# A change to a kernel

A Trainium2 kernel in raw Bass. Each change is traced through the code before it is run; then its result is given, and at the end why.

## The inputs

From the reference program:

~~~python
kernel_name = 'mk_adj_preln_d1_adj_r2_7eca2c'
_drawn_inputs = setup_inputs
def setup_inputs(seed: int=0):
    np.random.seed(seed)
    _w = jnp.asarray
    def _rec_inputs():
        import jax
        import jax.numpy as jnp
        _gk = jax.random.key(seed)
        x = -0.0002928 + 1 * jax.random.normal(jax.random.fold_in(_gk, 1), (8, 1024, 256), jnp.float32)
        _a = jax.random.bernoulli(jax.random.fold_in(_gk, 2), 0.00390625, (1024, 1024))
        _af = _a.astype(jnp.float32)
        adj = _af
        return (x, adj)
    x, adj = _rec_inputs()
    def _L0_gnn_setup():
        import jax, jax.numpy as jnp
        import numpy as np
        B, N, D, H = (4, 1024, 256, 8)
        HD = D // H
        key = jax.random.key(seed)
        ks = jax.random.split(key, 10)
        x = jax.random.normal(ks[0], (B, N, D), dtype=jnp.float32)
        adj = (jax.random.uniform(ks[1], (N, N)) < 0.1).astype(jnp.float32)
        s = 1.0 / np.sqrt(D)
        Wq = jax.random.normal(ks[2], (D, D), dtype=jnp.float32) * s
        Wk = jax.random.normal(ks[3], (D, D), dtype=jnp.float32) * s
        Wv = jax.random.normal(ks[4], (D, D), dtype=jnp.float32) * s
        Wo = jax.random.normal(ks[5], (D, D), dtype=jnp.float32) * s
        bq = jnp.zeros((D,), jnp.float32)
        bk = jnp.zeros((D,), jnp.float32)
        bv = jnp.zeros((D,), jnp.float32)
        bo = jnp.zeros((D,), jnp.float32)
        return {'x': x, 'adj': adj, 'Wq': Wq, 'bq': bq, 'Wk': Wk, 'bk': bk, 'Wv': Wv, 'bv': bv, 'Wo': Wo, 'bo': bo}
    _L0_gnn_all = _L0_gnn_setup()
    _L0_gnn_in = {k: v for k, v in _L0_gnn_all.items() if k in ('Wq', 'bq', 'Wk', 'bk', 'Wv', 'bv', 'Wo', 'bo')}
    del _L0_gnn_all
    return {'x': x, 'adj': adj, 'L0_gnn_Wq': _L0_gnn_in['Wq'], 'L0_gnn_bq': _L0_gnn_in['bq'], 'L0_gnn_Wk': _L0_gnn_in['Wk'], 'L0_gnn_bk': _L0_gnn_in['bk'], 'L0_gnn_Wv': _L0_gnn_in['Wv'], 'L0_gnn_bv': _L0_gnn_in['bv'], 'L0_gnn_Wo': _L0_gnn_in['Wo'], 'L0_gnn_bo': _L0_gnn_in['bo']}
def setup_inputs(seed=0):
    import zlib
    import numpy as np
    out = dict(_drawn_inputs(seed))
    spreads = {'L0_gnn_bq': (0.0, 0.664),
     'L0_gnn_bk': (0.0, 0.8),
     'L0_gnn_bv': (0.0, 0.1),
     'L0_gnn_bo': (0.0, 0.1)}
    factors = {}
    for name, (base, spread) in spreads.items():
        noise = np.random.default_rng([zlib.crc32(name.encode()), seed]).standard_normal(out[name].shape)
        drawn = base * np.exp(spread * noise) if base else spread * noise
        out[name] = jnp.asarray(drawn.astype(out[name].dtype))
    for name, factor in factors.items():
        out[name] = (out[name] * factor).astype(out[name].dtype)
    return out
~~~

## The kernel

This version passes the check below. Lines that stand in the diff are not repeated here, as marked.

~~~python
from contextlib import ExitStack
import concourse.bass as bass
from concourse import mybir
F32 = mybir.dt.float32
F32R = mybir.dt.float32r
ALU = mybir.AluOpType
ACT = mybir.ActivationFunctionType
P = 128
DMA = 16
def graph_attention(nc, x, adj, Wq, bq, Wk, bk, Wv, bv, Wo, bo, out):
    B, N, D = x.shape
    HD = 32
    HG = P // HD
    G = D // P
    TILES = N // P
    QH = 512
    HALVES = N // QH
    QT = QH // P
    CHUNKS = G * HALVES
    CU = HG * QT
    U = CHUNKS * CU
    QUARTERS = N // 256
    AHEAD = 5
    RING = 8
    HEADS = U // QT
    SCALE = -float(HD) ** -0.5
    REP = 2 * HG * DMA
    PREP = [("q", 1, (1, 3), 0), ("s", 3, (5,), -1), ("k", (1, 0), (7, 9), 0), ("o", (1, 0), (11, 12), -1),
            ("k", (1, 1), (13, 15), 0), ("q", 2, (17, 19), 0), ("s", 0, (21,), 0), ("o", (1, 1), (22, 23), -1),
            ("v", (1, 0), (24, 25), 0), ("q", 3, (27, 29), 0), ("v", (1, 1), (31, 33), 0),
            ("h", 0, (34,), 1), ("h", 1, (35,), 1), ("s", 1, (36,), 0), ("h", 2, (37,), 1), ("h", 3, (38,), 1),
# ... lines 32 to 39 stand in the diff
                  ("q", 2): 7, ("q", 3): 8},
           "s": {c: c + 1 for c in range(CHUNKS)},
           "v": {(0, 0): 1, (0, 1): 2, (1, 0): 3, (1, 1): 4},
           "o": {(0, 0): 1, (0, 1): 2, (1, 0): 3, (1, 1): 4}}
    OPERANDS_FOR_CHUNK = [3, 4, 7, 8]
    def nth(b, what, arg):
        if what in "qk":
            return 8 * b + NTH["qk"][(what, arg)]
        return 4 * b + NTH[what][arg]
    def prep_at(s, first, last):
        return [(w, a, n, at.index(s), len(at)) for w, a, at, n in PREP
                if s in at and not (first and n < 0 or last and n > 0)]
    def prep_out_at(s, first, last):
        return [(w, a, n) for w, a, n, i, count in prep_at(s - 1, first, last) if i == count - 1]
    AFTER = [(w, a) for w, a, _, n in PREP if n < 0]
    def wait_for(eng, semaphore, count, apart=False):
        if isinstance(count, int) and count <= 0:
            return
        eng.wait_ge(semaphore, count)
        if apart:
            eng.sem_inc(wait_passed, 1)
    with ExitStack() as ctx:
        def sb(name, shape, dt=F32):
            return ctx.enter_context(nc.sbuf_tensor(name, shape, dt))
        def ps(name, shape):
            return ctx.enter_context(nc.psum_tensor(name, shape, F32))
        def sem(name):
            return ctx.enter_context(nc.semaphore(name))
        mask = sb("mask", [P, TILES, N])
        k4 = [sb(f"k4_{g}", [P, HG, N], F32R) for g in range(G)]
        q4 = [sb(f"q4_{i}", [P, HG, QH], F32R) for i in range(2)]
        split = sb("split", [P, 2, QH], F32R)
        v_sb = [sb(f"v_{g}", [P, TILES, P]) for g in range(G)]
        ring = sb("ring", [P, RING, N])
        probs_t = sb("probs_t", [P, 2, TILES, QH])
        parts_sb = sb("parts_sb", [P, HG, QH])
        adder = sb("adder", [P, HD])
        xh = sb("xh", [P, QUARTERS, 2, D])
        h_t = sb("h_t", [P, G, N])
        attn_t = sb("attn_t", [P, HALVES + 1, QH])
        res = sb("res", [P, 2, 2, D])
        wq_sb, wk_sb, wv_sb, wo_sb = (sb(n, [P, G, D]) for n in ("wq_sb", "wk_sb", "wv_sb", "wo_sb"))
        bq_sb, bk_sb = sb("bq_sb", [P, G]), sb("bk_sb", [P, G])
        bv_sb, bo_sb = sb("bv_sb", [P, D]), sb("bo_sb", [P, D])
        ident = sb("ident", [P, P])
        rowmin, rowsum, rowinv = (sb(n, [P, RING]) for n in ("rowmin", "rowsum", "rowinv"))
        stats = sb("stats", [P, QUARTERS, 2, 6])
        moments = sb("moments", [P, QUARTERS, 2, 2])
        var_eps, rstd = (sb(n, [P, QUARTERS, 2]) for n in ("var_eps", "rstd"))
        minus_half = sb("minus_half", [P, 2])
        scores = [ps(f"scores_{i}", [P, N]) for i in range(2)]
# ... lines 91 to 96 stand in the diff
        x_loaded = [sem(f"x_loaded_{i}") for i in range(QUARTERS)]
        res_loaded = [sem(f"res_loaded_{i}") for i in range(2)]
        y_stored = [sem(f"y_stored_{i}") for i in range(2)]
        ident_zeroed, ident_ready = sem("ident_zeroed"), sem("ident_ready")
        adder_ready = sem("adder_ready")
        half_ready, mask_ready, wq_scaled = sem("half_ready"), sem("mask_ready"), sem("wq_scaled")
        bn_done, aggr_done, var_ready, rstd_ready = (sem(n) for n in ("bn_done", "aggr_done", "var_ready", "rstd_ready"))
        xn_ready = sem("xn_ready")
        product = {"h": sem("h_product"), "qk": sem("qk_product"), "v": sem("v_product"), "o": sem("o_product"),
                   "s": sem("s_product")}
# ... lines 107 to 112 stand in the diff
        exp_ready = sem("exp_ready")
        inv_ready = sem("inv_ready")
        probs_ready = sem("probs_ready")
        block_ready = [sem(f"block_ready_{i}") for i in range(2)]
        block_taken = [sem(f"block_taken_{i}") for i in range(2)]
        half_used = [sem(f"half_used_{i}") for i in range(2)]
        parts_taken = sem("parts_taken")
        attn_ready = sem("attn_ready")
        wait_passed = sem("wait_passed")
        def unit(u):
# ... lines 123 to 128 stand in the diff
                ts = eng.tensor_scalar(xh[:, q, t, :], xh[:, q, t, :], moments[:, q, t, 0:1], rstd[:, q, t:t + 1],
                                       ALU.subtract, ALU.mult)
            ts.then_inc(xn_ready, 1)
# ... lines 132 to 151 stand in the diff
            def load_res(b, half):
                for p in range(2):
                    wait_for(sp, y_stored[p], DMA * (2 * b + half), apart=True)
                    sp.dma_start(res[:, p, :, :], quarter_view(x, b, 2 * half + p)).then_inc(res_loaded[p], DMA)
            def store_y(b, half, p):
                wait_for(sp, y_ready, nth(b, "o", (half, p)), apart=True)
# ... lines 158 to 171 stand in the diff
                    for q in range(QUARTERS):
                        load_x(b + 1, q)
                spread(b, "k", (1, 0))
                if not first:
                    store_y(b - 1, 1, 0)
                spread(b, "k", (1, 1))
                spread(b, "q", 2)
                if not first:
                    store_y(b - 1, 1, 1)
                load_res(b, 0)
                spread(b, "q", 3)
                if not last:
                    spread(b + 1, "k", (0, 0))
                    spread(b + 1, "k", (0, 1))
                    spread(b + 1, "q", 0)
                store_y(b, 0, 0)
                store_y(b, 0, 1)
                load_res(b, 1)
            batch(0, first=True)
            with sp.Fori(1, B - 1) as b:
                batch(b)
            batch(B - 1, last=True)
            store_y(B - 1, 1, 0)
            store_y(B - 1, 1, 1)
            for p in range(2):
# ... lines 197 to 233 stand in the diff
            def prep_bank_free(b, what, arg):
                free = {"h": h_ready, "q": split_ready, "k": split_ready, "v": v_ready, "o": y_ready,
                        "s": attn_ready}[what]
                wait_for(pe, free, nth(b, what, arg))
# ... lines 238 to 244 stand in the diff
                                   k4[g][:, j, n * QH:(n + 1) * QH], start=True, stop=True)
                mm.then_inc(scores_ready, 1)
            def transposes(b, u):
                wait_for(pe, probs_ready, U * b + u + 1)
                for i in (1, 0):
                    wait_for(pe, block_taken[i], U * b + u)
                    for t in range(QT):
                        at = (i * QT + t) * P
                        mm = pe.transpose(block_t[i][:, t * P:(t + 1) * P], ring[:, u % RING, at:at + P], ident[:, :])
                    mm.then_inc(block_ready[i], 1)
            def attend(b, n, i):
                g, half, j, _ = unit(QT * n)
                wait_for(pe, block_taken[i], U * b + QT * (n + 1))
                if i == 0:
                    wait_for(pe, v_ready, nth(b, "v", (g, 1)))
                    wait_for(pe, parts_taken, HEADS * b + n)
                for t in range(QT):
                    mm = pe.matmul(parts[t * HD:(t + 1) * HD, :], v_sb[g][:, i * QT + t, j * HD:(j + 1) * HD],
                                   probs_t[:, j % 2, i * QT + t, :], start=(i == 0), stop=(i == 1))
# ... lines 264 to 278 stand in the diff
                score(0, u)
            def batch(b, first=False, last=False):
                before = (0, *FIRST[-1]) if first else (b - 1, "o", (0, 1))
                for s in range(U):
                    if s + AHEAD < U:
                        score(b, s + AHEAD)
                    elif not last:
                        score(b + 1, s + AHEAD - U)
                    transposes(b, s)
                    if s % QT in (0, 2):
                        if s >= QT:
                            attend(b, s // QT - 1, s % QT // 2)
                        elif not first:
                            attend(b - 1, HEADS - 1, s % QT // 2)
                    for what, arg, n, i, count in prep_at(s, first, last):
                        if i == 0:
                            prep_bank_free(*before)
                        prep_product(b + n, what, arg, i, count)
                        before = b + n, what, arg
            batch(0, first=True)
            with pe.Fori(1, B - 1) as b:
                batch(b)
            batch(B - 1, last=True)
            attend(B - 1, HEADS - 1, 0)
            attend(B - 1, HEADS - 1, 1)
            before = (B - 1, "o", (0, 1))
            for what, arg in AFTER:
                prep_bank_free(*before)
                prep_product(B - 1, what, arg)
                before = B - 1, what, arg
        @block.vector
        def _(dve):
            def norm_step(b, q, step):
                if step < 2:
                    if step == 0:
                        wait_for(dve, x_loaded[q], DMA * (b + 1))
                    bn = dve.bn_stats(stats[:, q, step, :], xh[:, q, step, :])
                    if step == 1:
                        bn.then_inc(bn_done, 1)
                elif step == 2:
                    wait_for(dve, bn_done, nth(b, "h", q), apart=True)
                    for t in range(2):
                        aggr = dve.bn_aggr(moments[:, q, t, :], stats[:, q, t, :])
                    aggr.then_inc(aggr_done, 1)
# ... lines 323 to 335 stand in the diff
                    wait_for(dve, product["v"], nth(b, what, arg))
# ... lines 337 to 352 stand in the diff
                dve.tensor_tensor_reduce(ring[:, slot, :], scores[u % 2][:, :], mask[:, half * QT + qt, :], 1.0, 3.4e38,
                                         ALU.add, ALU.min, rowmin[:, slot:slot + 1]).then_inc(masked_ready, 1)
            def invert_sum(b, u):
                wait_for(dve, exp_ready, U * b + u + 1)
                slot = u % RING
                dve.reciprocal(rowinv[:, slot:slot + 1], rowsum[:, slot:slot + 1]).then_inc(inv_ready, 1)
            def take_block(b, u):
                g, half, j, qt = unit(u)
                wait_for(dve, block_ready[0], U * b + u + 1)
                if u % QT == 0:
                    wait_for(dve, half_used[0], HEADS * b + u // QT - 1)
                dve.tensor_copy(probs_t[:, j % 2, 0:QT, qt * P:(qt + 1) * P],
                                block_t[0][:, :].rearrange("p (t n) -> p t n", n=P)).then_inc(block_taken[0], 1)
            for q in range(QUARTERS):
                for step in range(4):
                    norm_step(0, q, step)
                if q > 0:
                    normalise_x(dve, 0, q - 1)
            normalise_x(dve, 0, QUARTERS - 1)
            dve.wait_ge(wq_loaded, DMA)
            dve.wait_ge(biases_loaded, 4 * DMA)
# ... lines 374 to 381 stand in the diff
                invert_sum(0, u)
            def batch(b, first=False, last=False):
                for s in range(U):
                    busy = prep_out_at(s, first, last)
                    for what, arg, n in busy:
                        if what in "vo":
                            prep_out(b + n, what, arg)
                    if s + AHEAD < U:
                        mask_and_min(b, s + AHEAD)
                    elif not last:
                        mask_and_min(b + 1, s + AHEAD - U)
                    take_block(b, s)
                    if s + AHEAD - 1 < U:
                        invert_sum(b, s + AHEAD - 1)
                    elif not last:
                        invert_sum(b + 1, s + AHEAD - 1 - U)
                    for what, arg, n in busy:
                        if what in "qk":
                            prep_out(b + n, what, arg)
                    if not last:
                        for q, steps in enumerate(NORM):
                            if s in steps:
                                norm_step(b + 1, q, steps.index(s))
            batch(0, first=True)
            with dve.Fori(1, B - 1) as b:
                batch(b)
            batch(B - 1, last=True)
            for what, arg in AFTER:
# ... lines 410 to 429 stand in the diff
                act.activation(ring[:, slot, :], ring[:, slot, :], ACT.Exp, bias=rowmin[:, slot:slot + 1], scale=-1.0,
                               accum_out=rowsum[:, slot:slot + 1]).then_inc(exp_ready, 1)
            def take_block(b, u):
                g, half, j, qt = unit(u)
                wait_for(act, block_ready[1], U * b + u + 1)
                if u % QT == 0:
                    wait_for(act, half_used[1], HEADS * b + u // QT - 1)
                act.copy(probs_t[:, j % 2, QT:TILES, qt * P:(qt + 1) * P],
                         block_t[1][:, :].rearrange("p (t n) -> p t n", n=P)).then_inc(block_taken[1], 1)
            def take_parts(b, n):
                wait_for(act, half_used[1], HEADS * b + n + 1)
# ... lines 441 to 453 stand in the diff
                for s in range(U):
                    for what, arg, n in prep_out_at(s, first, last):
                        prep_out(b + n, what, arg)
                    if s % QT == QT - 1:
                        if s >= QT:
                            take_parts(b, s // QT - 1)
                        elif not first:
                            take_parts(b - 1, HEADS - 1)
                    take_block(b, s)
                    if s + AHEAD < U:
                        exponential(b, s + AHEAD)
                    elif not last:
                        exponential(b + 1, s + AHEAD - U)
            batch(0, first=True)
            with act.Fori(1, B - 1) as b:
                batch(b)
            batch(B - 1, last=True)
            take_parts(B - 1, HEADS - 1)
            for what, arg in AFTER:
                prep_out(B - 1, what, arg)
        @block.gpsimd
        def _(pool):
            def root(b, q):
                wait_for(pool, var_ready, nth(b, "h", q))
                pool.tensor_tensor(rstd[:, q, :], var_eps[:, q, :], minus_half[:, :], ALU.pow).then_inc(rstd_ready, 1)
            def divide(b, u):
                wait_for(pool, inv_ready, U * b + u + 1, apart=True)
                slot = u % RING
                pool.tensor_scalar(ring[:, slot, :], ring[:, slot, :], rowinv[:, slot:slot + 1], 1.0,
                                   ALU.mult, ALU.mult).then_inc(probs_ready, 1)
            def bias_res(b, half):
                for p in range(2):
# ... lines 486 to 494 stand in the diff
            pool.affine_select(out=ident[:, :], in_=ident[:, :], compare_op=ALU.not_equal, fill=1.0, base=0,
                               pattern=[[-1, P]], channel_multiplier=1).then_inc(ident_ready, 1)
            pool.wait_ge(ident_ready, 1)
            for t in range(HG):
                add = pool.tensor_copy(adder[t * HD:(t + 1) * HD, :], ident[t * HD:(t + 1) * HD, t * HD:(t + 1) * HD])
            add.then_inc(adder_ready, 1)
            pool.wait_ge(adder_ready, 1)
            pool.wait_ge(half_ready, 1)
            for q in range(QUARTERS):
                root(0, q)
            for i in range(TILES):
                pool.wait_ge(adj_loaded[i], DMA)
                pool.tensor_scalar(mask[:, i, :], mask[:, i, :], -1.0, -1e9, ALU.add, ALU.mult).then_inc(mask_ready, 1)
            pool.wait_ge(biases_loaded, 4 * DMA)
            def batch(b, first=False, last=False):
                for u in range(U):
                    divide(b, u)
                    for q, steps in enumerate(NORM):
                        if u == steps[-1] + AHEAD - 1 and not last:
                            root(b + 1, q)
                            normalise_x(pool, b + 1, q)
                    if u == QT and not first:
                        bias_res(b - 1, 1)
                    if u == 2 * CU:
                        bias_res(b, 0)
            batch(0, first=True)
            with pool.Fori(1, B - 1) as b:
                batch(b)
            batch(B - 1, last=True)
            bias_res(B - 1, 1)
_INS = ["x", "adj", "L0_gnn_Wq", "L0_gnn_bq", "L0_gnn_Wk", "L0_gnn_bk", "L0_gnn_Wv", "L0_gnn_bv", "L0_gnn_Wo", "L0_gnn_bo"]
def kernel(**inputs):
    import numpy as _np
    import concourse.bacc as _bacc
    from concourse import mybir as _mybir
    from concourse.bass_utils import run_bass_kernel_spmd as _run
    nc = _bacc.Bacc("TRN2", target_bir_lowering=False, num_devices=1)
    arrays, args = {}, []
    for name in _INS:
        a = _np.ascontiguousarray(inputs[name])
        arrays[f"in_{name}_dram"] = a
        args.append(nc.dram_tensor(f"in_{name}_dram", a.shape, _mybir.dt.from_np(a.dtype), kind="ExternalInput").ap())
    shape = arrays["in_x_dram"].shape
    args.append(nc.dram_tensor("out_0_dram", shape, _mybir.dt.float32, kind="ExternalOutput").ap())
    graph_attention(nc, *args)
    r = _run(nc, [arrays], core_ids=[0])
    return r.results[0]["out_0_dram"]
~~~

## The check

Each version is built for the chip and then run in the instruction-level simulator with its race detector on. The run must end, and the outputs must be finite and agree with the reference within bounds. A version can fail by a data race, a semaphore race, a deadlock, NaN or inf, wrong values, a read of memory that it has not written, or a refusal by the build. The simulator fills memory that was never written with NaN and refuses most reads of bytes that still belong to an earlier tile.

## Change 1, to the kernel above

~~~diff
--- before.py
+++ after.py
@@ -32,8 +32,9 @@
             ("k", (0, 0), (39, 40), 1), ("v", (0, 0), (42, 43), 1), ("k", (0, 1), (44, 45), 1),
             ("v", (0, 1), (47, 48), 1), ("q", 0, (49, 51), 1), ("s", 2, (53,), 0), ("o", (0, 0), (55, 57), 0),
             ("o", (0, 1), (59, 61), 0)]
-    FIRST = [("h", 0), ("h", 1), ("h", 2), ("h", 3), ("k", (0, 0)), ("k", (0, 1)),
-             ("v", (0, 0)), ("v", (0, 1)), ("q", 0)]
+    FIRST = [("h", 0), ("h", 1), ("h", 2), ("h", 3), ("k", (0, 0)), ("k", (0, 1)), ("q", 0),
+             ("v", (0, 0)), ("v", (0, 1))]
+    FIRST_SPLIT = {("k", (0, 0)): RING - 3, ("k", (0, 1)): RING - 2, ("q", 0): RING - 1}
     NORM = [(11, 13, 14, 15), (17, 18, 19, 21), (22, 23, 25, 27), (28, 29, 31, 32)]
     NTH = {"h": {q: q + 1 for q in range(QUARTERS)},
            "qk": {("k", (0, 0)): 1, ("k", (0, 1)): 2, ("q", 0): 3, ("q", 1): 4, ("k", (1, 0)): 5, ("k", (1, 1)): 6,
@@ -91,6 +92,7 @@
         block_t = [ps(f"block_t_{i}", [P, QT * P]) for i in range(2)]
         parts = ps("parts", [P, QH])
         prep = ps("prep", [P, QH])
+        first_banks = [prep, block_t[0], block_t[1], parts]
         adj_loaded = [sem(f"adj_loaded_{i}") for i in range(TILES)]
         wk_loaded, wq_loaded, wv_loaded, wo_loaded = (sem(f"w{n}_loaded") for n in "kqvo")
         biases_loaded = sem("biases_loaded")
@@ -107,6 +109,7 @@
         h_ready, hi_ready, split_ready, v_ready, y_ready = (
             sem(n) for n in ("h_ready", "hi_ready", "split_ready", "v_ready", "y_ready"))
         spread_done = sem("spread_done")
+        first_spread = [sem(f"first_spread_{j}") for j in range(HG)]
         res_biased = sem("res_biased")
         scores_ready = sem("scores_ready")
         masked_ready = sem("masked_ready")
@@ -123,6 +126,14 @@
             return u // (HALVES * CU), u // CU % HALVES, u // QT % HG, u % QT
         def quarter_view(t, b, q):
             return t[b, q * 256:(q + 1) * 256, :].rearrange("(t p) d -> p t d", p=P)
+        def is_first(b, what, arg):
+            return isinstance(b, int) and b == 0 and (what, arg) in FIRST_SPLIT
+        def split_for(b, what, arg):
+            if is_first(b, what, arg):
+                return ring[:, FIRST_SPLIT[(what, arg)], :].rearrange("p (t n) -> p t n", n=QH).bitcast(F32R)
+            return split[:, :, :]
+        def spreads_before(b, what, arg):
+            return REP * (nth(b, what, arg) - 1 - len(FIRST_SPLIT))
         def normalise_x(eng, b, q):
             wait_for(eng, rstd_ready, nth(b, "h", q), apart=True)
             for t in range(2):
@@ -132,20 +143,22 @@
         block = ctx.enter_context(nc.Block())
         @block.sync
         def _(sp):
+            def spread_head(b, what, arg, j, done):
+                rows = split_for(b, what, arg)[j * HD:(j + 1) * HD, :, :].bitcast(F32)
+                for r in range(2):
+                    if what == "k":
+                        dst = k4[arg[0]][r * 2 * HD:(r + 1) * 2 * HD, j, arg[1] * QH:(arg[1] + 1) * QH]
+                        src = rows[:, r, :].unsqueeze(1).broadcast_to([HD, 2, QH])
+                    else:
+                        dst = q4[arg % 2][r * 2 * HD:(r + 1) * 2 * HD, j, :]
+                        src = rows
+                    sp.dma_start(dst.bitcast(F32), src).then_inc(done, DMA)
             def spread(b, what, arg):
                 wait_for(sp, split_ready, nth(b, what, arg), apart=True)
                 back = CU * (arg - 1) if what == "q" else HALVES * CU * (arg[0] - 1)
                 wait_for(sp, scores_ready, U * b + back, apart=True)
                 for j in range(HG):
-                    rows = split[j * HD:(j + 1) * HD, :, :].bitcast(F32)
-                    for r in range(2):
-                        if what == "k":
-                            dst = k4[arg[0]][r * 2 * HD:(r + 1) * 2 * HD, j, arg[1] * QH:(arg[1] + 1) * QH]
-                            src = rows[:, r, :].unsqueeze(1).broadcast_to([HD, 2, QH])
-                        else:
-                            dst = q4[arg % 2][r * 2 * HD:(r + 1) * 2 * HD, j, :]
-                            src = rows
-                        sp.dma_start(dst.bitcast(F32), src).then_inc(spread_done, DMA)
+                    spread_head(b, what, arg, j, spread_done)
             def load_x(b, q):
                 wait_for(sp, product["h"], nth(b - 1, "h", q), apart=True)
                 sp.dma_start(xh[:, q, :, :], quarter_view(x, b, q)).then_inc(x_loaded[q], DMA)
@@ -158,14 +171,25 @@
                 sp.dma_start(quarter_view(out, b, 2 * half + p), res[:, p, :, :]).then_inc(y_stored[p], DMA)
             for q in range(QUARTERS):
                 load_x(0, q)
+            def load_weights(w, t, loaded):
+                sp.dma_start(t[:, :, :], w.rearrange("(c p) n -> p c n", p=P)).then_inc(loaded, DMA)
+            load_weights(Wk, wk_sb, wk_loaded)
+            load_weights(Wq, wq_sb, wq_loaded)
             for v, t in ((bq, bq_sb), (bk, bk_sb)):
                 sp.dma_start(t[:, :], v.rearrange("(g p) -> p g", p=P),
                              allow_slow_non_contiguous=True).then_inc(biases_loaded, DMA)
+            load_weights(Wv, wv_sb, wv_loaded)
             for v, t in ((bv, bv_sb), (bo, bo_sb)):
                 sp.dma_start(t[:, :], v.partition_broadcast(P)).then_inc(biases_loaded, DMA)
-            for what, arg in FIRST:
-                if what in "qk":
-                    spread(0, what, arg)
+            for i in range(TILES):
+                sp.dma_start(mask[:, i, :], adj[i * P:(i + 1) * P, :]).then_inc(adj_loaded[i], DMA)
+            load_weights(Wo, wo_sb, wo_loaded)
+            for heads in ((0, 1), (2, 3)):
+                for what, arg in FIRST_SPLIT:
+                    if heads[0] == 0:
+                        wait_for(sp, split_ready, nth(0, what, arg))
+                    for j in heads:
+                        spread_head(0, what, arg, j, first_spread[j])
             def batch(b, first=False, last=False):
                 spread(b, "q", 1)
                 if not last:
@@ -197,37 +221,37 @@
                 sp.wait_ge(y_stored[p], DMA * 2 * B)
         @block.tensor
         def _(pe):
-            def prep_product(b, what, arg, i=0, count=1):
+            def prep_product(b, what, arg, i=0, count=1, bank=prep):
                 if what == "h":
                     wait_for(pe, xn_ready, nth(b, "h", arg))
                     for c in range(G):
                         for t in range(2):
-                            mm = pe.transpose(prep[:, (2 * c + t) * P:(2 * c + t + 1) * P],
+                            mm = pe.transpose(bank[:, (2 * c + t) * P:(2 * c + t + 1) * P],
                                               xh[:, arg, t, c * P:(c + 1) * P], ident[:, :])
                 elif what in "qk":
                     g, half = divmod(arg, HALVES) if what == "q" else arg
                     w = wq_sb if what == "q" else wk_sb
                     for c in range(i * G // count, (i + 1) * G // count):
-                        mm = pe.matmul(prep[:, :], w[:, c, g * P:(g + 1) * P], h_t[:, c, half * QH:(half + 1) * QH],
+                        mm = pe.matmul(bank[:, :], w[:, c, g * P:(g + 1) * P], h_t[:, c, half * QH:(half + 1) * QH],
                                        start=(c == 0), stop=(c == G - 1))
                 elif what == "v":
                     g, half = arg
                     for t in range(i * QT // count, (i + 1) * QT // count):
                         at = half * QH + t * P
                         for c in range(G):
-                            mm = pe.matmul(prep[:, t * P:(t + 1) * P], h_t[:, c, at:at + P],
+                            mm = pe.matmul(bank[:, t * P:(t + 1) * P], h_t[:, c, at:at + P],
                                            wv_sb[:, c, g * P:(g + 1) * P], start=(c == 0), stop=(c == G - 1))
                 elif what == "s":
                     wait_for(pe, parts_taken, HEADS * b + HG * (arg + 1))
                     for j in range(HG):
-                        mm = pe.matmul(prep[j * HD:(j + 1) * HD, :], adder[:, :], parts_sb[:, j, :], start=True, stop=True)
+                        mm = pe.matmul(bank[j * HD:(j + 1) * HD, :], adder[:, :], parts_sb[:, j, :], start=True, stop=True)
                 else:
                     half, pair = arg
                     wait_for(pe, attn_ready, nth(b, "s", HALVES + half))
                     for t in range(i * 2 // count, (i + 1) * 2 // count):
                         at = (2 * pair + t) * P
                         for g in range(G):
-                            mm = pe.matmul(prep[:, t * D:(t + 1) * D], attn_t[:, half if g == 0 else HALVES, at:at + P],
+                            mm = pe.matmul(bank[:, t * D:(t + 1) * D], attn_t[:, half if g == 0 else HALVES, at:at + P],
                                            wo_sb[:, g, :], start=(g == 0), stop=(g == G - 1))
                 if i == count - 1:
                     mm.then_inc(product["qk" if what in "qk" else what], 1)
@@ -238,7 +262,9 @@
             def score(b, u):
                 g, half, j, qt = unit(u)
                 if u % CU == 0:
-                    wait_for(pe, spread_done, REP * (8 * b + OPERANDS_FOR_CHUNK[u // CU]))
+                    wait_for(pe, spread_done, REP * (8 * b + OPERANDS_FOR_CHUNK[u // CU] - len(FIRST_SPLIT)))
+                if isinstance(b, int) and b == 0 and u < CU and qt == 0:
+                    pe.wait_ge(first_spread[j], 2 * len(FIRST_SPLIT) * DMA)
                 wait_for(pe, masked_ready, U * b + u - 1)
                 for n in range(N // QH):
                     mm = pe.matmul(scores[u % 2][:, n * QH:(n + 1) * QH], q4[half][:, j, qt * P:(qt + 1) * P],
@@ -264,15 +290,15 @@
                 mm.then_inc(half_used[i], 1)
             pe.wait_ge(ident_ready, 1)
             for n, (what, arg) in enumerate(FIRST):
-                if n > 0:
-                    prep_bank_free(0, *FIRST[n - 1])
+                if n >= len(first_banks):
+                    prep_bank_free(0, *FIRST[n - len(first_banks)])
                 if (what, arg) == ("k", (0, 0)):
                     pe.wait_ge(wk_loaded, DMA)
                 if (what, arg) == ("v", (0, 0)):
                     pe.wait_ge(wv_loaded, DMA)
                 if (what, arg) == ("q", 0):
                     pe.wait_ge(wq_scaled, 1)
-                prep_product(0, what, arg)
+                prep_product(0, what, arg, bank=first_banks[n % len(first_banks)])
             pe.wait_ge(wo_loaded, DMA)
             pe.wait_ge(adder_ready, 1)
             for u in range(AHEAD):
@@ -323,13 +349,14 @@
                 else:
                     wait_for(dve, aggr_done, nth(b, "h", q))
                     dve.tensor_scalar(var_eps[:, q, :], moments[:, q, :, 1], 1e-5, None, ALU.add).then_inc(var_ready, 1)
-            def prep_out(b, what, arg):
+            def prep_out(b, what, arg, bank=prep):
                 if what in "qk":
                     g = arg // HALVES if what == "q" else arg[0]
                     wait_for(dve, hi_ready, nth(b, what, arg))
-                    dve.scalar_tensor_tensor(out=split[:, 1, :], in0=prep[:, :],
+                    parts_of = split_for(b, what, arg)
+                    dve.scalar_tensor_tensor(out=parts_of[:, 1, :], in0=bank[:, :],
                                              scalar=(bq_sb if what == "q" else bk_sb)[:, g:g + 1],
-                                             in1=split[:, 0, :].bitcast(F32),
+                                             in1=parts_of[:, 0, :].bitcast(F32),
                                              op0=ALU.add, op1=ALU.subtract).then_inc(split_ready, 1)
                 elif what == "v":
                     g, half = arg
@@ -337,16 +364,19 @@
                     wait_for(dve, half_used[1], HEADS * b + HEADS // G * (g - 1))
                     bias = bv_sb[:, g * P:(g + 1) * P].unsqueeze(1).broadcast_to([P, QT, P])
                     dve.tensor_tensor(v_sb[g][:, half * QT:(half + 1) * QT, :],
-                                      prep[:, :].rearrange("p (t n) -> p t n", n=P), bias, ALU.add).then_inc(v_ready, 1)
+                                      bank[:, :].rearrange("p (t n) -> p t n", n=P), bias, ALU.add).then_inc(v_ready, 1)
                 elif what == "o":
                     half, pair = arg
                     wait_for(dve, product["o"], nth(b, what, arg))
                     wait_for(dve, res_biased, nth(b, what, arg))
-                    dve.tensor_tensor(res[:, pair, :, :], prep[:, :].rearrange("p (t n) -> p t n", n=D),
+                    dve.tensor_tensor(res[:, pair, :, :], bank[:, :].rearrange("p (t n) -> p t n", n=D),
                                       res[:, pair, :, :], ALU.add).then_inc(y_ready, 1)
             def mask_and_min(b, u):
                 g, half, j, qt = unit(u)
                 dve.wait_ge(mask_ready, half * QT + qt + 1)
+                if isinstance(b, int) and b == 0 and u == RING - len(FIRST_SPLIT):
+                    for done in first_spread:
+                        dve.wait_ge(done, 2 * len(FIRST_SPLIT) * DMA)
                 wait_for(dve, block_ready[1], U * b + u + 1 - RING)
                 wait_for(dve, scores_ready, U * b + u + 1, apart=True)
                 slot = u % RING
@@ -374,8 +404,8 @@
             dve.tensor_scalar(bq_sb[:, :], bq_sb[:, :], SCALE, None, ALU.mult)
             dve.tensor_scalar(wq_sb[:, :, :], wq_sb[:, :, :], SCALE, None, ALU.mult).then_inc(wq_scaled, 1)
             dve.wait_ge(wq_scaled, 1)
-            for what, arg in FIRST:
-                prep_out(0, what, arg)
+            for n, (what, arg) in enumerate(FIRST):
+                prep_out(0, what, arg, first_banks[n % len(first_banks)])
             for u in range(AHEAD):
                 mask_and_min(0, u)
             for u in range(AHEAD - 1):
@@ -410,20 +440,20 @@
                 prep_out(B - 1, what, arg)
         @block.scalar
         def _(act):
-            def prep_out(b, what, arg):
+            def prep_out(b, what, arg, bank=prep):
                 if what == "h":
                     wait_for(act, product["h"], nth(b, what, arg))
-                    act.activation(h_t[:, :, arg * 256:(arg + 1) * 256], prep[:, :].rearrange("p (c n) -> p c n", c=G),
+                    act.activation(h_t[:, :, arg * 256:(arg + 1) * 256], bank[:, :].rearrange("p (c n) -> p c n", c=G),
                                    ACT.Relu).then_inc(h_ready, 1)
                 elif what in "qk":
                     g = arg // HALVES if what == "q" else arg[0]
                     wait_for(act, product["qk"], nth(b, what, arg))
-                    wait_for(act, spread_done, REP * (nth(b, what, arg) - 1))
-                    act.activation(split[:, 0, :], prep[:, :], ACT.Identity,
+                    wait_for(act, spread_done, spreads_before(b, what, arg))
+                    act.activation(split_for(b, what, arg)[:, 0, :], bank[:, :], ACT.Identity,
                                    bias=(bq_sb if what == "q" else bk_sb)[:, g:g + 1]).then_inc(hi_ready, 1)
                 elif what == "s":
                     wait_for(act, product["s"], nth(b, what, arg))
-                    act.copy(attn_t[:, min(arg, HALVES), :], prep[:, :]).then_inc(attn_ready, 1)
+                    act.copy(attn_t[:, min(arg, HALVES), :], bank[:, :]).then_inc(attn_ready, 1)
             def exponential(b, u):
                 wait_for(act, masked_ready, U * b + u + 1)
                 slot = u % RING
@@ -441,13 +471,11 @@
                 if n % HG == 0:
                     wait_for(act, product["s"], CHUNKS * b + n // HG)
                 act.copy(parts_sb[:, n % HG, :], parts[:, :]).then_inc(parts_taken, 1)
-            for i in range(TILES):
-                act.dma_start(mask[:, i, :], adj[i * P:(i + 1) * P, :]).then_inc(adj_loaded[i], DMA)
             for n, (what, arg) in enumerate(FIRST):
                 if n == QUARTERS:
                     act.wait_ge(biases_loaded, 4 * DMA)
                     act.wait_ge(wq_scaled, 1)
-                prep_out(0, what, arg)
+                prep_out(0, what, arg, first_banks[n % len(first_banks)])
             for u in range(AHEAD):
                 exponential(0, u)
             def batch(b, first=False, last=False):
@@ -486,9 +514,6 @@
                     wait_for(pool, res_loaded[p], DMA * (2 * b + half + 1))
                     bias = bo_sb[:, :].unsqueeze(1).broadcast_to([P, 2, D])
                     pool.tensor_tensor(res[:, p, :, :], res[:, p, :, :], bias, ALU.add).then_inc(res_biased, 1)
-            for w, t, loaded in ((Wk, wk_sb, wk_loaded), (Wq, wq_sb, wq_loaded), (Wv, wv_sb, wv_loaded),
-                                 (Wo, wo_sb, wo_loaded)):
-                pool.dma_start(t[:, :, :], w.rearrange("(c p) n -> p c n", p=P)).then_inc(loaded, DMA)
             pool.memset(minus_half[:, :], -0.5).then_inc(half_ready, 1)
             pool.memset(ident[:, :], 0.0).then_inc(ident_zeroed, 1)
             pool.wait_ge(ident_zeroed, 1)
~~~

### Trace

1. The hunks, in order.
- FIRST moves ("q",0) ahead of the two v entries. FIRST_SPLIT maps k00, k01 and q0 to ring slots 5, 6 and 7.
- first_banks = [prep, block_t[0], block_t[1], parts] is new, and so are four first_spread semaphores.
- is_first, split_for and spreads_before are added.
- spread_head is factored out of spread.
- SP takes over the weight, bias and mask loads. It issues the first spreads by pairs of heads on first_spread[j].
- prep_product gets a bank parameter.
- score subtracts 3 operands from its spread_done count and waits on first_spread[j].
- The PE prologue waits on FIRST[n-4] in place of FIRST[n-1].
- DVE prep_out gets a bank and writes split_for. mask_and_min waits on all first_spread at u = 5.
- ACT prep_out likewise. The ACT mask loads and the Pool weight loads go.

2. NTH against the new order. The q/k products use one semaphore, with k00=1, k01=2, q0=3. The v products have their own, 1 and 2. Moving q0 before v leaves both counts monotone on PE, ACT and DVE.

3. Ring staging size. A slot holds N = 1024 fp32, seen as 2 x 512, so it matches `[P, 2, QH]` exactly. The bitcasts back to F32 mirror those on `split`. ACT writes row 0 and increments hi_ready. DVE waits on hi_ready, writes row 1 and increments split_ready. SP waits on split_ready before it reads. Each staged byte is written before its read.

4. Can the ring be overwritten while the first spreads still read slots 5 to 7? The prologue runs mask_and_min for u = 0..4, slots 0..4. At u = 5 DVE waits for each first_spread[j] to reach 2*3*16 = 96. Per j there are three operands with two DMAs each, 6*16 = 96. Only the full total satisfies the wait, so all staged reads have landed.

5. Do the spread_done counts still agree? The first three operands no longer count. For q1 in batch 0, spreads_before gives REP*(4-1-3) = 0, and `split` is fresh. For k10 it gives REP*1. score in chunk 0 of batch 0 waits REP*(3-3) = 0 plus first_spread[j] at j = 0..3. Batch 0 then spreads q1, k10, k11, q2, q3 and the next k00, k01, q0, eight operands. Batch 1 chunk 0 waits REP*(8+3-3) = REP*8, which is exact. The last pre-loop operand is accounted for.

6. Moved loads. SP issues weights, biases and masks with no wait between them, then waits for split_ready 1, 2, 3. None of those DMAs depends on a spread. Pool still waits adj_loaded[i] at 16, and DVE waits wq_loaded and biases at 4*16. No wait cycle is formed by this order. Each destination is written first by its own DMA.

7. Bank rotation by hand. n=0..8 gives h0 prep, h1 block_t0, h2 block_t1, h3 parts, k00 prep, k01 block_t0, q0 block_t1, v00 parts, v01 prep. Is a bank free on reuse? k00 waits h_ready>=1 (h0 read), k01 waits 2, q0 waits 3, v00 waits 4, and v01 waits split_ready>=1 (k00 read by ACT, then DVE). As bank protection each is right.

8. Hand-over to the main loop. transposes(0,0) skips its block_taken wait because the count is 0. It waits probs_ready 1, which follows Pool's divide, DVE's inv_ready and DVE's prologue prep_out calls. The split_ready reads of block_t0 and block_t1 are behind that. The first attend into parts waits v_ready for v01, later on DVE than v00. prep is guarded by `before = (0, *FIRST[-1])`, now v01. These hold.

9. The old wait on FIRST[n-1] also carried another dependence. At n=4, old code waited for h3, so h_ready>=4, before k00. Who else orders the h_t reads? The q/k branch of prep_product is printed whole. It contains only `pe.matmul(bank[:, :], w[:, c, g * P:(g + 1) * P], h_t[:, c, half * QH:(half + 1) * QH]`, with no wait on h_ready.

10. Run the new waits against those reads. ACT writes h_t[:, :, arg*256:(arg+1)*256] and raises h_ready, one per quarter.
- k00 (half 0) reads columns 0..511, written by h0 and h1, so it needs h_ready>=2. It waits `prep_bank_free(0, *FIRST[0])`, which is h_ready>=1.
- k01 (half 1) reads 512..1023, written by h2 and h3, so it needs 4. It waits for 2.
- q0 (half 0) needs 2 and waits for 3.
- v00 needs 2 and waits for 4.
So k00 lacks the second quarter and k01 lacks both of its quarters.

11. Does another wait close this? Between h3 and k00 PE waits only wk_loaded, which a DMA raises. The h products wait xn_ready, raised after DVE normalises. DVE's normalise waits rstd_ready, fed by Pool, and none of that chain waits on h_ready. For k01 no further wait is added. `pe.wait_ge(wq_scaled, 1)` comes later, at q0, and DVE raises it with no printed wait on ACT. PE's own order covers its transposes into PSUM, not ACT's Relu into SBUF. The Trainium skill's overview says the engines run in parallel and are ordered only by semaphores. The gap stays open.

12. What does the run see? By k00's time quarter 1's Relu has probably finished, since the norms of quarters 2 and 3 lie between. For k01, h3's Relu of 512 elements runs beside k00's two fp32 matmuls of 512 columns. The value may well be there in time, yet the write and the read remain unordered. If the Relu were late, the read would find NaN fill in h_t. The missing order is schedule independent, while the NaN is only possible.

13. Semaphore checks on what remains: first_spread[j] is incremented by SP DMAs only, and both waiting engines use the full total 96. split_ready, hi_ready and product["qk"] each keep one incrementing engine. No second fault emerges here.

14. Weighing. Staging, counts, bank reuse and hand-over close on printed lines. The shortened bank wait drops the producer wait that k00 and k01 need on h_t. The forecast is a data race between ACT's h_t write (h1 for k00, h2 and h3 for k01) and PE's matmul read. NaN or an unwritten read is the less likely first report.

Verdict before the run: it fails with a data race (chance of passing: 4 in 100).

### Result

The version failed with a data race.

~~~text
RaceCondition: Single-core race (core 0)
READ(h_t) without proper synchronization with prior op WRITE(h_t) which is Activation instruction #2, but this READ is only synchronized with Activation instructions through #1.
Prior Instruction I-6756 : ACT Activation wait:S[h_product]>=2 out=[dt.float32@h_t_set+256:[[2048, 128], [1024, 2], [1, 256]]] in=[dt.float32@block_t_0_set:[[512, 128], [1, 512]], 0, 1, 0] func=ActivationFunctionType.Relu  update:S[h_ready]++1
Current Instruction I-573 :  PE Matmult wait:S[wk_loaded]>=16 out=[dt.float32@prep_set:[[512, 128], [1, 512]]] in=[dt.float32@h_t_set:[[2048, 128], [1, 512]], dt.float32@wk_sb_set:[[512, 128], [1, 128]]] start_tensor_calc=True stop_tensor_calc=False tile_size=(128, 128) tile_position=(0, 0) 
~~~

## Trying a fix

Step 10 found this fault: the read in I-573 is k00's first matmul, ordered only through Activation #1 (h0), while I-6756, Activation #2, is h1's Relu. The repair must supply h_ready>=2 before k00 and, for the same slip, 4 before k01.

~~~diff
--- before.py
+++ after.py
@@ -291,4 +291,6 @@
             pe.wait_ge(ident_ready, 1)
             for n, (what, arg) in enumerate(FIRST):
+                if what == "k":
+                    wait_for(pe, h_ready, nth(0, "h", 2 * arg[1] + 1))
                 if n >= len(first_banks):
                     prep_bank_free(0, *FIRST[n - len(first_banks)])
~~~

The new wait asks for h_ready 2 at k00 and 4 at k01. The q0, v00 and v01 products follow on PE and inherit 4. No cycle arises, since ACT raises all four counts from h products issued earlier in other banks. The rotation over four banks remains. The remaining risk is a second race or semaphore fault in left-out lines; the printed staging, spread and bank counts agree, so a pass is likely. Chance of passing: 88 in 100.

The patched version passed the check.

The passing run confirms that ordering k00 and k01 after their `h_t` writers removes the race and ends in correct values; it was not run on a chip. The patch cures the fault and adds no order that the reads do not need. The k01 wait was not tested alone. The forecast's "h products issued earlier in other banks" is false in part: h0 uses `prep`, as k00 does, and h1 uses `block_t[0]`, as k01 does.

## Why change 1 failed

A wait on a semaphore orders a reader only after the increments that it asks for and the work that those follow, so a wait that frees a bank stands in for a producer wait only while it covers both. The rule comes from the code and the message. Before the change, the single bank `prep` made the wait ahead of k00 ask for all four Relu writes.

A chip could read stale `h_t` too, depending on timing (not run): the Trainium skill's architecture page says engines run in parallel and synchronize only through semaphores.

The trace in hindsight. Steps 9 to 11 decided it, and they hold.

One slip is in step 1: "SP takes over the weight, bias and mask loads". The bias loads were already on SP; only weights (from Pool) and masks (from ACT) moved. It affects nothing.

The counts recount correctly: 6*16 = 96 per head, REP*1 for k10, REP*8 for batch 1, and the bank rotation. Step 12's timing remarks were guesses, and the results do not settle them. The failing run stopped at the k00 race, so the gap at k01 rests on the code: the patched version mended both together. The q0 and v00 products also reach the counts they need by their bank waits (3 and 4), and v01 follows v00 on PE. These orders rest on places in `FIRST`, so a later reorder of it has to check them again.

To carry over. When a single buffer becomes several and its reuse wait is moved back, list which data dependences the old wait also carried, and check each consumer's count against every write it reads.
